# A change to a kernel

A Trainium2 kernel in raw Bass. Each change is traced through the code before it is run; then its result is given, and at the end why.

## The inputs

From the reference program:

~~~python
kernel_name = 'mk_metaformer_d2_conv_nchw96_d6ddd1'
~~~

The reference program's inputs, by name, type and shape:

~~~text
x: float32 [32, 96, 56, 56]
L0_conv_w_exp: float32 [576, 96]
L0_conv_g1: float32 [576]
L0_conv_b1: float32 [576]
L0_conv_m1: float32 [576]
L0_conv_v1: float32 [576]
L0_conv_w_dw: float32 [576, 1, 3, 3]
L0_conv_g2: float32 [576]
L0_conv_b2: float32 [576]
L0_conv_m2: float32 [576]
L0_conv_v2: float32 [576]
L0_conv_w_se1: float32 [24, 576]
L0_conv_b_se1: float32 [24]
L0_conv_w_se2: float32 [576, 24]
L0_conv_b_se2: float32 [576]
L0_conv_w_proj: float32 [96, 576]
L0_conv_g3: float32 [96]
L0_conv_b3: float32 [96]
L0_conv_m3: float32 [96]
L0_conv_v3: float32 [96]
L0_ffn_W1: float32 [384, 96]
L0_ffn_b1: float32 [384]
L0_ffn_W2: float32 [96, 384]
L0_ffn_b2: float32 [96]
L1_conv_w1: float32 [96, 96]
L1_conv_b1: float32 [96]
L1_conv_w21: float32 [96, 96]
L1_conv_b21: float32 [96]
L1_conv_w22: float32 [96, 96]
L1_conv_b22: float32 [96]
L1_conv_w3: float32 [96, 96]
L1_conv_b3: float32 [96]
L1_conv_gn1_w: float32 [96]
L1_conv_gn1_b: float32 [96]
L1_conv_gn2_w: float32 [96]
L1_conv_gn2_b: float32 [96]
L1_ffn_W1: float32 [384, 96]
L1_ffn_b1: float32 [384]
L1_ffn_W2: float32 [96, 384]
L1_ffn_b2: float32 [96]
~~~

## The kernel

This version passes the check below. Parts that the changes do not touch are left out, as marked.

~~~python
import concourse.bass as bass
from concourse import mybir
fp32, fp16, fp8, i32 = mybir.dt.float32, mybir.dt.float16, mybir.dt.float8e5, mybir.dt.int32
ALU = mybir.AluOpType
ACT = mybir.ActivationFunctionType
NIMG, C, HH, WW = 32, 96, 56, 56
NPOS = HH * WW
ROWS = 7
NT = HH // ROWS
TW = ROWS * WW
MID, SEH = 576, 24
NCH = MID // 128
CW = MID - NCH * 128
NCK = NCH + 1
NDV = NCH - 1
AHEAD = 2
PH = 4
UNITS, SLOTS = 3, 4
NGR = (MID - NDV * 128) // 32
PW = WW + 2
TAPS = 9
HALF = HH // 2
NTH = HALF // ROWS
QH = HALF // PH
EROWS = QH + 1
XROWS = PH * (2 * QH + 1)
HID, NHC = 4 * C, 4 * C // 128
GP = WW + 1
GLEN = (HH + 2) * GP + 2
SW = ROWS * GP
VR, VW = 32, NPOS // 32
VT = VR // NT
QUAD = 32
SEEDS, ITERS = 3, 3
NEWT = 3 * ITERS
RSQRT_SEED = float(0x5F3759DF - ITERS * (1 << 23) - (1 << 31))
EPS_BN, EPS_LNC, EPS_LNT, EPS_GN = 1e-3, 1e-6, 1e-5, 1e-5
EPS_B = (EPS_LNT, EPS_LNC, EPS_LNT)
RING = 3
NQ = C // 32
PERIOD = 10000
TIMES = {
    "SP": {
        "load_x": (1832,), "rstd_a": (4902,), "fetch_a": (4931, 5374, 5857, 5900, 6400, 6627, 6900, 6929),
        "save_s": (5677, 6677, 6723, 6855, 7082, 7091, 7815, 8098), "texp 0": (8799, 9304, 10303, 10366),
        "texp 1": (11310, 11671, 11721, 12321), "texp 2": (13348, 13418, 13488, 13551),
        "fetch_s": (17458, 17933, 18453, 18458, 18703, 18742, 19029, 19049), "rstd 0": (20616,),
        "fetch 0": (20784, 20831, 20837, 20843, 21157, 21301, 21302, 21694), "rstd 1": (22328,),
        "fetch 1": (23260, 23290, 23343, 23381, 23422, 23460, 23664, 24595),
        "shift": (24665, 24876, 24982, 25058, 25721, 25722, 26264, 26463), "rstd 2": (28520,),
        "fetch 2": (28558, 28645, 28683, 28721, 29544, 30077, 30293, 30355),
        "store": (30260, 30746, 30809, 30936, 31085, 31161, 31687, 31821)},
    "PE": {
        "center_a": (2930, 3375, 3666, 3845, 3961, 3995, 3996, 4332),
        "var_a": (3849, 3859, 3904, 4073, 4097, 4335, 4336, 4364),
        "expand 0": (4853, 5512, 6134, 6250, 6252, 6330, 6871, 7379), "texp 0": (6825, 7264, 9741, 9748),
        "expand 1": (9717, 9794, 10020, 10610, 10846, 11218, 11556, 11586),
        "tconv 0": (10144, 10175, 10366, 10439), "texp 1": (10623, 10774, 10855, 11064),
        "tconv 1": (11286, 12720, 12732, 12931),
        "expand 2": (11680, 11776, 11786, 11908, 12142, 12300, 12700, 13244),
        "texp 2": (12910, 12979, 13135, 13185), "tconv 2": (13285, 13293, 13549, 13565), "se1": (16104,),
        "se2": (16249,), "proj": (16959, 17245, 18111, 18371, 18743, 19027, 19118, 19481),
        "center 0": (17920, 18618, 18664, 18783, 19245, 19269, 19345, 19725),
        "var 0": (18224, 18950, 19026, 19276, 19320, 19439, 19788, 20048),
        "up 0": (20590, 20691, 20820, 20999, 21106, 21313, 21736, 21751),
        "down 0": (20895, 21070, 21285, 21468, 21775, 21812, 21914, 22130),
        "center 1": (21198, 21342, 21717, 21788, 21901, 22051, 22192, 22285),
        "var 1": (21301, 21882, 21898, 21969, 22002, 22247, 22316, 22492),
        "conv1": (23128, 23220, 23267, 23280, 23352, 23553, 23686, 23799), "gn 0": (23891,),
        "combo": (24379, 24390, 24475, 24764, 25147, 25452, 25664, 26125),
        "fold": (24412, 24606, 25058, 25389, 25481, 26025, 26580, 26807), "gn 1": (26897,), "gn_weights": (27054,),
        "conv3": (27269, 27378, 27421, 27431, 27445, 27554, 27627, 27656),
        "center 2": (27342, 27444, 27451, 27595, 27692, 27896, 27902, 28087),
        "var 2": (27561, 27593, 27629, 27662, 27904, 27977, 28134, 28192),
        "up 1": (28932, 29089, 29395, 29645, 29904, 29955, 30150, 30276),
        "down 1": (29306, 29371, 29844, 30061, 30210, 30287, 30534, 30893)},
    "ACT": {
        "center_a": (3485, 3805, 3930, 4351, 4378, 4548, 4596, 4650),
        "expand 0": (6378, 6780, 6997, 7100, 7119, 7160, 7222, 7725), "texp 0": (7251, 7299, 9535, 9633),
        "silu2 0": (9468, 11523), "expand 1": (9508, 9893, 9929, 10551, 10751, 11101, 11648, 11677),
        "tconv 0": (10085, 10155, 10238, 10511), "texp 1": (10563, 10604, 10929, 10941),
        "tconv 1": (11611, 12565, 12823, 13054),
        "expand 2": (11794, 11926, 12012, 12099, 12492, 12547, 12613, 13259),
        "texp 2": (12890, 12957, 13020, 13053), "tconv 2": (13317, 13414, 13522, 13740), "silu2 1": (13568, 15111),
        "silu2 2": (15691, 16435), "se1": (16781,), "se3": (17081,),
        "center 0": (18314, 18522, 18606, 18654, 18957, 19185, 19453, 19722),
        "up 0": (20539, 20595, 20669, 20760, 21031, 21664, 21674, 21954),
        "quant 0": (20620, 20725, 20935, 21087, 21665, 21874, 22049, 22110),
        "down 0": (20780, 20974, 21142, 21612, 21871, 21986, 22243, 22370),
        "center 1": (21062, 21527, 21699, 22036, 22103, 22330, 22481, 22487),
        "conv1": (23102, 23136, 23231, 23444, 23504, 23673, 23742, 23780), "gelu1": (24516, 24920, 24926, 24944),
        "combo": (25176, 25335, 25376, 25414, 25883, 26039, 26540, 26805),
        "fold": (25278, 25839, 25946, 26117, 26395, 26634, 27208, 27210),
        "center 2": (27415, 27791, 27840, 28151, 28221, 28266, 28312, 28313),
        "up 1": (28783, 28817, 29461, 29488, 29721, 29760, 29974, 30095),
        "quant 1": (28883, 29012, 29470, 29636, 29854, 30087, 30187, 30414),
        "down 1": (29201, 29327, 29696, 29841, 30089, 30260, 30503, 30688)},
    "DVE": {
        "rstd_a": (4562,), "norm_a": (4688, 5183, 5364, 5669, 5951, 6083, 6315, 6746),
        "dw 0 0": (7077, 7355, 7798, 7838, 8090, 8167, 8442, 8730, 9009),
        "dw 0 1": (9411, 9665, 9728, 9762, 10489, 10889, 11068, 11263, 11389),
        "dw 1 0": (11390, 11529, 11692, 11791, 11927, 12015, 12234, 12474, 12573),
        "dw 1 1": (12592, 12739, 12740, 12771, 12786, 12994, 13087, 13121, 13604),
        "dw 2 0": (13684, 13954, 14444, 14454, 14463, 14662, 14672, 14681, 14689),
        "dw 2 1": (14841, 14914, 14949, 15049, 15131, 15208, 15227, 15507, 15613), "se2": (16447,),
        "se3": (16491,), "x1": (17306, 17733, 18175, 18354, 18720, 18735, 19002, 19329), "rstd 0": (19808,),
        "norm 0": (20453, 20716, 20806, 20891, 20919, 21149, 21471, 21642),
        "quant 0": (20896, 20897, 21085, 21378, 21533, 21766, 21879, 22067),
        "add 0": (21271, 21379, 21500, 21592, 21878, 21940, 22330, 22364), "rstd 1": (22484,),
        "norm 1": (22762, 22770, 22800, 22914, 23023, 23172, 23762, 23773),
        "stats": (23021, 23252, 23434, 23633, 24011, 24040, 24050, 24211), "gn 0": (24236,),
        "sum": (25868, 26122, 26191, 26273, 26318, 26492, 26551, 26599), "gn 1": (26707,), "gn_weights": (27007,),
        "x2": (27258, 27377, 27481, 27586, 27684, 27745, 27801, 27916), "rstd 2": (28296,),
        "norm 2": (28378, 28562, 28718, 28794, 29241, 29352, 29799, 29815),
        "quant 1": (28495, 28955, 29252, 29541, 29770, 30051, 30060, 30369),
        "add 1": (29194, 29242, 30058, 30155, 30192, 30802, 30858, 31244)},
    "POOL": {
        "norm_a": (12718, 12775, 12862, 12887, 12912, 13053, 16342, 17167), "gn 0": (27816,)},
}
LEAD = {
    1: ("load_x", "center_a", "var_a", "rstd_a", "fetch_a", "norm_a", "save_s", "expand 0", "expand 1", "dw 0 0", "dw 0 1"),
    0: ("expand 2", "dw 1 0", "dw 1 1", "dw 2 0", "dw 2 1", "silu2 0", "silu2 1", "silu2 2", "texp 0", "texp 1",
        "texp 2", "tconv 0", "tconv 1", "tconv 2", "se1", "se2", "se3", "fetch_s", "proj", "x1", "center 0", "var 0",
        "rstd 0"),
    -2: ("fetch 2", "norm 2", "up 1", "quant 1", "down 1", "add 1", "store"),
}
WHOLE = ("load_x", "rstd_a", "rstd", "se1", "se2", "se3", "gn", "gn_weights")
USES_RING = ("center_a", "center", "expand", "texp", "tconv", "se1", "se2", "proj", "down", "fold")
def lead_of(family):
    return next((lead for lead, families in LEAD.items() if family in families), -1)
def timetable():
    plan = {engine: [] for engine in TIMES}
    for engine, families in TIMES.items():
        for family, times in families.items():
            name, *index = family.split()
            for t, time in enumerate(times):
                step = (name, *map(int, index)) if name in WHOLE else (name, *map(int, index), t)
                plan[engine] += [(PERIOD * m + time, m - lead_of(family), step) for m in range(NIMG)]
        plan[engine].sort()
    return plan
def with_banks():
    plan = timetable()
    read_at = {(i, step): time for engine in ("DVE", "ACT") for time, i, step in plan[engine]
               if engine == "ACT" or step[0] in ("x1", "se2")}
    last = {bank: None for bank in range(RING)}
    free = {bank: bank - PERIOD * NIMG for bank in range(RING)}
    sums = {}
    bank_of = {}
    out = {"PE": []}
    for _, i, step in plan["PE"]:
        bank = prev = None
        if step[0] in USES_RING:
            bank = min(free, key=lambda b: free[b])
            prev = last[bank]
            last[bank] = (step, i)
            reader = ("x1", step[1]) if step[0] == "proj" else step
            bank_of[i, reader] = bank
            free[bank] = read_at[i, reader]
        elif step[0] in ("var", "var_a") and step[-1] == 0:
# ... lines 160 to 166 left out
def program(nc, x, w, out, s_dram, var_dram):
    sb = nc.alloc_sbuf_tensor
    XFULL = [sb(f"x{n}", [128, NPOS], fp32) for n in range(2)]
    X = [buf[0:C, :] for buf in XFULL]
    XCA = sb("xc_a", [128, XROWS * WW], fp32)
    Hm = [sb(f"mid{n}", [128, PW * PW], fp32) for n in range(2)]
    ACC0 = [sb(f"conv0_{n}", [128, HALF * WW], fp32) for n in range(3)]
    ACC = [None] + [sb(f"conv{k}", [128, NPOS], fp32) for k in range(1, NCH)]
    ACC4 = sb("conv4", [128, HALF * WW], fp32)
    EB = sb("phases", [128, SLOTS, EROWS * PW], fp32)
    FB = sb("phases_on", [128, SLOTS, QH * PW], fp32)
    SQA = [sb(f"sq_a{n}", [128, TW], fp32) for n in range(2)]
    RA = [sb(f"r_a{n}", [C, TW], fp32) for n in range(2)]
    XN8 = [sb(f"xn8_{n}", [128, TW], fp8) for n in range(2)]
    XC0 = sb("xc_0", [C, NPOS], fp32)
    GFULL = sb("g", [128, GLEN], fp32)
    G = GFULL[0:C, :]
    XCB = G[:, 0:NPOS]
    SH = [sb(f"shifted{n}", [128, 4, SW], fp32) for n in range(2)]
    n16, n8 = NHC * TW, NHC * TW // 2
    HB = sb("hidden", [128, n16 + n8], fp32)
# ... lines 188 to 192 left out
    T = [buf[:, 0:NQ * TW].rearrange("p (m n) -> p m n", m=NQ) for buf in (T0, HB)]
    Y2 = [sb(f"ffn_out{n}", [C, TW], fp16) for n in range(2)]
    SQB = [sb(f"sq_b{n}", [128, TW], fp32) for n in range(2)]
    RB = [sb(f"r_b{n}", [C, TW], fp32) for n in range(2)]
    WEXP = sb("w_exp", [128, MID], fp32)
    BN = sb("bn", [128, 4, NCK], fp32)
    SCB = sb("bn_affine", [128, 2, NCK], fp32)
    WDW = sb("w_dw", [128, NDV, TAPS], fp32)
    WT = sb("w_phase", [128, NGR * 3 * 2], fp32)
    BSE2 = sb("b_se2", [128, NCK], fp32)
    WP = sb("w_proj", [128, NCK + 1, C], fp32)
    WPS = sb("w_proj_gated", [128, NCK + 1, C], fp32)
    SE1 = sb("w_se1", [128, NCK, SEH], fp32)
    SE2 = XFULL[0][C:C + SEH, 0:NCK * 128]
    BSE1 = XFULL[0][C:C + SEH, NCK * 128:NCK * 128 + 1]
    S1 = XFULL[0][C:C + SEH, NCK * 128 + 1:NCK * 128 + 2]
    BN3 = sb("bn3", [C, 4], fp32)
    B3 = sb("bn3_bias", [C, 1], fp32)
    TWZ = sb("w_toeplitz", [128, NGR * 3 * 2, 32], fp32)
    CEN = sb("centering", [128, C], fp32)
    MEAN = sb("mean_w", [C, C], fp32)
    ROW = sb("row_select", [128, NT - 1 + QUAD], fp32)
    WL1 = sb("w_l1", [128, 4, C], fp32)
    VL1 = sb("v_l1", [C, 8], fp32)
    WC = sb("w_combo", [128, 2, C], fp32)
    FOLD = sb("fold", [128, 32], fp32)
    W3S = sb("w3_scaled", [128, C], fp32)
    W1Q = sb("w1_q", [128, 2, HID], fp8)
    W2Q = sb("w2_q", [128, 2, NHC, C], fp8)
    B1Q = sb("b1_q", [128, 2, NHC], fp32)
    B2Q = sb("b2_q", [C, 2], fp32)
    SUMS = sb("pool_sums", [128, 2 * NDV + PH * UNITS], fp32)
    GATE = sb("gate", [128, 3, NCK], fp32)
    V = {th: sb(f"var_{th}", [VT * QUAD, VW], fp32) for th in "ab"}
    Y = {th: sb(f"rstd_{th}", [VT * QUAD, VW], fp32) for th in "ab"}
    TMP = {th: sb(f"newton_{th}", [VT * QUAD, VW], fp32) for th in "ab"}
    ST = sb("bn_stats", [C, NT, 6], fp32)
    GN = sb("gn_small", [C, 12], fp32)
    AG_M, AG_V, MU, DV, EV, GV, GY, GT, GA, GC, GM, B3C = range(12)
    ring = [nc.alloc_psum_tensor(f"bank{n}", [128, 512], fp32) for n in range(RING)]
    small_a, small_b = (nc.alloc_psum_tensor(f"sums_{th}", [128, 512], fp32) for th in "ab")
    PB = nc.alloc_psum_tensor("b_banks", [128, 3, 512], fp32)
    VPS = {"a": small_a[:, 0:VW], "c": small_a[:, 128:128 + VW], "b": small_b[:, 0:VW]}
    GNP = small_b[0:C, 400:404]
    names = """rows_cleared weights_loaded late_loaded constants_ready setup_dve setup_pool
        x_loaded centered_a squared_a varsummed_a seed_a rstd_a rstd_stored_a normed_a xplus_a s_stored
        expanded activated1 convolved activated2 t_expanded t_activated t_copied t_convolved t_activated2
        se_matmul se_scalar se_vector projected layer0_done
        centered_c squared_c varsummed_c seed_c rstd_c rstd_stored_c
        centered_b squared_b varsummed_b seed_b rstd_b rstd_stored_b normed_b
        up_done up_evacuated biased quantised down_done down_evacuated down_biased ffn_added
        conv1_done conv1_evacuated stats_done gn_vector gn_matmul gn_rstd gn_affine g_padded gelu1_done
        combos_done gelus_done folded z_stored w3_scaled conv3_done conv3_added""".split()
    sem = {n: nc.alloc_semaphore(n) for n in names}
    rstd_loaded = {th: [nc.alloc_semaphore(f"rstd_loaded_{th}{n}") for n in range(2)] for th in "ab"}
    s_loaded = [nc.alloc_semaphore(f"s_loaded{n}") for n in range(2)]
    shifted = [nc.alloc_semaphore(f"shifted{n}") for n in range(2)]
    stored = [nc.alloc_semaphore(f"stored{t}") for t in range(NT)]
    N_EXP = NDV * NT
    N_TE, N_TC = UNITS * SLOTS, UNITS * PH
    N_COPY = 2 * SLOTS
    N_DW = NDV * 2 * TAPS
    N_SHIFT = 5
    GN_V, GN_P = 7, 3
    def at(count):
        return max(count, 0)
    def tile(buf, t, p=C):
        return buf[0:p, t * TW:(t + 1) * TW]
    def conv(k, h, parity):
        return ACC[k][:, h * HALF * WW:(h + 1) * HALF * WW] if k else ACC0[2 if h else parity][:, :]
    def xc_tile(t, p=C):
        return XCA[0:p, WW + t * TW:WW + (t + 1) * TW]
    def xc_phase(s, h):
        return XCA[:, :].rearrange("p (q s w) -> p s q w", s=PH, w=WW)[:, s, QH * h:QH * h + EROWS, :]
    def slot_of(u, p):
        return (p, u) if u < 2 else (SLOTS + p % 2, p // 2)
    def phase_rows(buf, p, q, c):
        return buf[:, p, :].rearrange("p (q w) -> p q w", w=PW)[:, 0:q, c:c + WW]
    def conv_rows(u, r):
        half = conv(NDV, u, 0) if u < 2 else ACC4[:, :]
        return half.rearrange("p (q r w) -> p r q w", r=PH, w=WW)[:, r, :, :]
    def mid_rows(n, r, rows, c=1):
        return Hm[n][:, :].rearrange("p (h w) -> p h w", w=PW)[:, r:r + rows, c:c + WW]
    def g_rows(r, rows):
        a = (r + 1) * GP + 1
        return G[:, a:a + rows * GP].rearrange("p (h w) -> p h w", w=GP)[:, :, 0:WW]
    def g_pads():
        return G[:, 2 * GP:2 * GP + HH * GP].rearrange("p (h w) -> p h w", w=GP)[:, :, 0:1]
    def rows(ap):
        return ap.rearrange("p (h w) -> p h w", w=WW)
    def wait_sums(pe, prev):
        if prev is None:
            return
        (name, *a), i = prev
        if name == "var_a":
            pe.wait_ge(sem["seed_a"], at(3 * (i + 1) + 1))
        elif a[0] == 0:
            pe.wait_ge(sem["seed_c"], at(3 * i + 1))
        else:
            pe.wait_ge(sem["seed_b"], at(3 * (2 * (i - 1) + a[0] - 1) + 1))
    def wait_bank(pe, prev):
        if prev is None:
            return
        (name, *a), i = prev
        if name == "center_a":
            pe.wait_ge(sem["squared_a"], at(NT * (i + 1) + a[0] + 1))
        elif name == "center":
            L, t = a
            pe.wait_ge(sem["squared_b" if L else "squared_c"], at(NT * (2 * (i - 1) + L - 1 if L else i) + t + 1))
        elif name == "expand":
            k, t = a
            pe.wait_ge(sem["activated1"], at(N_EXP * (i + (k < AHEAD)) + NT * k + t + 1))
        elif name == "texp":
            pe.wait_ge(sem["t_activated"], at(N_TE * i + SLOTS * a[0] + a[1] + 1))
        elif name == "tconv":
            pe.wait_ge(sem["t_activated2"], at(N_TC * i + PH * a[0] + a[1] + 1))
        elif name == "down":
            pe.wait_ge(sem["down_evacuated"], at(NT * (2 * (i - 1 - a[0]) + a[0]) + a[1] + 1))
        elif name == "fold":
            pe.wait_ge(sem["z_stored"], at(NT * (i - 1) + a[0] + 1))
        elif name == "se1":
            pe.wait_ge(sem["se_scalar"], at(2 * i + 1))
        elif name == "se2":
            pe.wait_ge(sem["se_vector"], at(3 * i + 1))
        elif name == "proj":
            pe.wait_ge(sem["layer0_done"], at(NT * i + a[0] + 1))
    def vector_newton(y, v, tmp, s, base):
        n = 0
        for it in range(ITERS):
            if n:
                nc.vector.wait_ge(sem[s], at(base + n))
            nc.vector.scalar_tensor_tensor(out=tmp, in0=y, scalar=float(4 ** (ITERS - it)), in1=y,
                                           op0=ALU.mult, op1=ALU.mult).then_inc(sem[s], 1)
            nc.vector.wait_ge(sem[s], at(base + n + 1))
            nc.vector.tensor_tensor(tmp, tmp, v, ALU.mult).then_inc(sem[s], 1)
            nc.vector.wait_ge(sem[s], at(base + n + 2))
            nc.vector.scalar_tensor_tensor(out=y, in0=tmp, scalar=-3.0, in1=y,
                                           op0=ALU.add, op1=ALU.mult).then_inc(sem[s], 1)
            n += 3
    def vector_seed(y, v, s, base):
        nc.vector.wait_ge(sem[s], at(base + 1))
        nc.vector.tensor_scalar(y.bitcast(i32), v.bitcast(i32), 1, None, ALU.logical_shift_right)\
            .then_inc(sem[s], 1)
        nc.vector.wait_ge(sem[s], at(base + 2))
        nc.vector.tensor_scalar(y.bitcast(i32), y.bitcast(i32), -1.0, RSQRT_SEED, ALU.mult, ALU.add)\
            .then_inc(sem[s], 1)
    def sync_steps(sp):
        def rstd_out(th, bufs, count):
            sp.wait_ge(sem[f"rstd_{th}"], at(NEWT * count))
            dram = var_dram[th]
            slices = dram.rearrange("(t j c) -> j t c", t=NT, j=VT)
            for j in range(VT):
                sp.dma_start(slices[j, :, :], Y[bufs][QUAD * j:QUAD * j + NT, :])\
                    .then_inc(sem[f"rstd_stored_{th}"], 16)
        def rstd_in(row, t, stored_rows, buf, normed, norm_before):
            if t == 0:
                sp.wait_ge(sem[f"rstd_stored_{row}"], at(16 * VT * stored_rows))
            sp.wait_ge(sem[normed], at(norm_before))
            sp.dma_start(buf[:, :], var_dram[row][t * TW:(t + 1) * TW].partition_broadcast(C))\
                .then_inc(rstd_loaded["a" if row == "a" else "b"][t % 2], 16)
        for i, (name, *arg), _, _ in plan["SP"]:
            a, b, e, n, parity = i, i - 1, i - 2, i + 1, i % 2
            XA, XB = X[parity], X[1 - parity]
            has_next = n < NIMG
            if name == "load_x":
                for t in range(NT):
                    sp.wait_ge(stored[t], at(16 * b))
                if n == 1:
                    sp.wait_ge(sem["constants_ready"], 1)
                sp.dma_start(XA[:, :], x[n, :, :]).then_inc(sem["x_loaded"], 16)
            elif name == "rstd_a":
                sp.wait_ge(sem["normed_a"], at(NT * n))
                rstd_out("a", "a", n + 1)
                sp.wait_ge(sem["layer0_done"], at(NT * a))
            elif name == "fetch_a":
                t = arg[0]
                rstd_in("a", t, n + 1, RA[t % 2], "normed_a", NT * n + t - 1 if t >= 2 else 0)
            elif name == "save_s":
                store_s(sp, n, arg[0], XA)
            elif name == "rstd":
                L = arg[0]
                if L == 0:
                    sp.wait_ge(sem["normed_b"], at(NT * (3 * a - 2)))
                    rstd_out("c", "a", a + 1)
                else:
                    sp.wait_ge(sem["normed_b"], at(NT * (3 * b + 2 * (L - 1))))
                    rstd_out("b", "b", 2 * b + L)
            elif name == "fetch":
                L, t = arg
                m = e if L == 2 else b
                rstd_in("b" if L else "c", t, 2 * m + L if L else m + 1, RB[t % 2], "normed_b",
                        NT * (3 * m + L) + t - 1)
            elif name == "texp":
                u, p = arg
                sp.wait_ge(sem["t_activated"], at(N_TE * a + SLOTS * u + p + 1))
                sp.dma_start(FB[0:64, p, :], EB[64:128, p, 0:QH * PW]).then_inc(sem["t_copied"], 16)
                sp.dma_start(FB[64:128, p, :], EB[0:64, p, PW:EROWS * PW]).then_inc(sem["t_copied"], 16)
            elif name == "shift":
                t = arg[0]
                if t == 0:
                    sp.wait_ge(sem["g_padded"], at(3 * (b + 1)))
                sp.wait_ge(sem["gelu1_done"], at(NT // 2 * b + min((ROWS * t + ROWS) // (2 * ROWS) + 1, NT // 2)))
                sp.wait_ge(sem["combos_done"], at(NQ * (NT * b + t - 1)))
                a0 = (ROWS * t + 1) * GP + 1
                buf = SH[t % 2]
                sp.dma_start(buf[32:64, :, :], G[32:64, a0:a0 + SW].unsqueeze(1).to_broadcast([32, 4, SW]))\
                    .then_inc(shifted[t % 2], 16)
                for g, d in ((0, -1), (2, 1)):
                    sp.dma_start(buf[32 * g:32 * g + 32, 0, :], G[32 * g:32 * g + 32, a0 - d:a0 - d + SW])\
                        .then_inc(shifted[t % 2], 16)
                    src = bass.AP(tensor=GFULL, offset=32 * g * GLEN + a0 - d * GP - d,
                                  ap=[[GLEN, 32], [d, 3], [1, SW]])
                    sp.dma_start(buf[32 * g:32 * g + 32, 1:4, :], src).then_inc(shifted[t % 2], 16)
            elif name == "fetch_s":
                t = arg[0]
                if t == 0:
                    sp.wait_ge(sem["s_stored"], at(16 * NT * (a + 1)))
                    if has_next:
                        sp.wait_ge(sem["normed_a"], at(NT * (n + 1)))
                load_s(sp, a, t)
            elif name == "store":
                t = arg[0]
                sp.wait_ge(sem["ffn_added"], at(2 * NT * e + NT + t + 1))
                sp.dma_start(out[e, :, t * TW:(t + 1) * TW], tile(XA, t)).then_inc(stored[t], 16)
    def store_s(sp, n, t, XA):
        sp.wait_ge(sem["xplus_a"], at(NT * n + t + 1))
        sp.dma_start(s_dram[n, :, t * TW:(t + 1) * TW], tile(XA, t)).then_inc(sem["s_stored"], 16)
    def load_s(sp, a, t):
        sp.wait_ge(sem["layer0_done"], at(NT * a + t - 1 if t >= 2 else 0))
        sp.dma_start(RA[t % 2][:, :], s_dram[a, :, t * TW:(t + 1) * TW]).then_inc(s_loaded[t % 2], 16)
    def tensor_steps(pe):
        mm = nc.tensor.matmul
        def columns(o, weights, x, start=True, stop=True):
            for j in range(0, weights.shape[-1], QUAD):
                last = mm(o[j:j + QUAD, :], weights[:, j:j + QUAD], x, start=start, stop=stop)
            return last
        def var_rows(th, t, sq):
            row = ROW[:, NT - 1 - t:NT - 1 - t + QUAD]
            for j in range(VT):
                last = mm(VPS[th][QUAD * j:QUAD * j + QUAD, :], row, sq[:, j * VW:(j + 1) * VW],
                          start=(t == 0), stop=(t == NT - 1))
            last.then_inc(sem[f"varsummed_{th}"], 1)
        for i, (name, *arg), bank, prev in plan["PE"]:
            a, b, e, n, parity = i, i - 1, i - 2, i + 1, i % 2
            XA, XB = X[parity], X[1 - parity]
            if name == "center_a":
                t = arg[0]
                if t == 0:
                    pe.wait_ge(sem["x_loaded"], at(16 * (n + 1)))
                wait_bank(pe, prev)
                columns(ring[bank][0:C, 0:TW], CEN[:, :], tile(XFULL[parity], t, 128))\
                    .then_inc(sem["centered_a"], 1)
            elif name == "var_a":
                t = arg[0]
                if t == 0:
                    wait_sums(pe, prev)
                pe.wait_ge(sem["squared_a"], at(NT * n + t + 1))
                var_rows("a", t, SQA[t % 2])
            elif name == "expand":
                k, t = arg
                pe.wait_ge(sem["normed_a"], at(NT * (n if k < AHEAD else a) + t + 1))
                wait_bank(pe, prev)
                columns(ring[bank][:, 0:TW], WEXP[:, 128 * k:128 * k + 128], xc_tile(t, 128))\
                    .then_inc(sem["expanded"], 1)
            elif name == "texp":
                u, p = arg
                group, h = slot_of(u, p)
                pe.wait_ge(sem["normed_a"], at(NT * a + (NT if h else NTH + 1)))
                wait_bank(pe, prev)
                m0 = NDV * 128 + 32 * group
                for q in range(PH):
                    last = mm(ring[bank][32 * q:32 * q + 32, 0:EROWS * WW], WEXP[:, m0:m0 + 32], xc_phase(q, h),
                              start=True, stop=True)
                last.then_inc(sem["t_expanded"], 1)
            elif name == "tconv":
                u, r = arg
                if r == 0:
                    pe.wait_ge(sem["t_activated"], at(N_TE * a + SLOTS * (u + 1)))
                elif r == 2:
                    pe.wait_ge(sem["t_copied"], at(16 * N_COPY * (UNITS * a + u + 1)))
                wait_bank(pe, prev)
                for dx in range(3):
                    for p in range(SLOTS):
                        g = slot_of(u, p)[0]
                        last = mm(ring[bank][32 * p:32 * p + 32, 0:TW], TWZ[:, (3 * g + dx) * 2 + r % 2, :],
                                  phase_rows(EB if r < 2 else FB, p, QH, dx), start=(dx == 0), stop=(dx == 2))
                last.then_inc(sem["t_convolved"], 1)
            elif name == "se1":
# ... lines 481 to 493 left out
            elif name == "proj":
# ... lines 495 to 499 left out
                for k in range(NCH):
                    columns(o, WPS[:, k, :], tile(conv(k, t // NTH, parity), t % NTH, 128), start=(k == 0), stop=False)
                columns(o, WPS[:, NCH + t // NTH, :], tile(ACC4, t % NTH, 128), start=False, stop=True)\
                    .then_inc(sem["projected"], 1)
            elif name == "center":
# ... lines 505 to 511 left out
                wait_bank(pe, prev)
                columns(ring[bank][0:C, 0:TW], CEN[:, :], tile(XFULL[1 - parity if L else parity], t, 128))\
                    .then_inc(sem["centered_b" if L else "centered_c"], 1)
            elif name == "var":
# ... lines 516 to 541 left out
            elif name == "conv1":
# ... lines 543 to 546 left out
                elif t >= 3:
                    pe.wait_ge(sem["conv1_evacuated"], at(NT * b + t - 2))
                columns(PB[0:C, t % 3, 0:TW], WL1[:, 0, :], tile(GFULL, t, 128))\
                    .then_inc(sem["conv1_done"], 1)
            elif name == "gn":
                q = 2 * b + arg[0]
                for n_, col in ((1, AG_M), (4, EV)):
# ... lines 554 to 580 left out
            elif name == "conv3":
# ... lines 582 to 585 left out
                if t >= 3:
                    pe.wait_ge(sem["conv3_added"], at(NT * b + t - 2))
                columns(PB[0:C, t % 3, 0:TW], W3S[:, :], tile(GFULL, t, 128))\
                    .then_inc(sem["conv3_done"], 1)
    def scalar_steps(act):
        f = nc.scalar.activation
        def center_out(src, xc, sq, s):
            f(xc, src, ACT.Copy)
            f(sq, src, ACT.Square).then_inc(sem[s], 1)
        for i, (name, *arg), bank, _ in plan["ACT"]:
            a, b, e, n, parity = i, i - 1, i - 2, i + 1, i % 2
            has_next = n < NIMG
            if name == "center_a":
                t = arg[0]
                if t == 0:
                    act.wait_ge(sem["expanded"], at(N_EXP * n))
                    act.wait_ge(sem["t_expanded"], at(N_TE * n))
                    act.wait_ge(sem["varsummed_c"], at(NT * a))
                    act.wait_ge(sem["xplus_a"], at(NT * n))
                act.wait_ge(sem["varsummed_a"], at(NT * n + t - 1))
                act.wait_ge(sem["centered_a"], at(NT * n + t + 1))
                center_out(ring[bank][0:C, 0:TW], xc_tile(t), SQA[t % 2][0:C, :], "squared_a")
            elif name == "expand":
                k, t = arg
# ... lines 610 to 646 left out
            elif name == "center":
                L, t = arg
                o = ring[bank][0:C, 0:TW]
                if L == 0:
                    if t == 0 and has_next:
                        act.wait_ge(sem["varsummed_a"], at(NT * (n + 1)))
                    act.wait_ge(sem["normed_b"], at(NT * 3 * (a - 1) + t + 1))
                    act.wait_ge(sem["varsummed_c"], at(NT * a + t - 1))
                    act.wait_ge(sem["centered_c"], at(NT * a + t + 1))
                    center_out(o, tile(XC0, t), SQA[t % 2][0:C, :], "squared_c")
                else:
                    q = 2 * b + L - 1
# ... lines 659 to 661 left out
                    act.wait_ge(sem["centered_b"], at(NT * q + t + 1))
                    center_out(o, tile(XCB, t), SQB[t % 2][0:C, :], "squared_b")
            elif name == "up":
                g, t = arg
# ... lines 666 to 701 left out
            elif name == "fold":
                t = arg[0]
                act.wait_ge(sem["folded"], at(NT * b + t + 1))
                f(tile(XCB, t), ring[bank][0:C, 0:TW], ACT.Copy).then_inc(sem["z_stored"], 1)
    def vector_steps(dve):
        v = nc.vector
        def seed(th, q, eps, bufs):
            dve.wait_ge(sem[f"varsummed_{th}"], at(NT * (q + 1)))
            dve.wait_ge(sem[f"rstd_{th}"], at(NEWT * q))
            dve.wait_ge(sem[f"rstd_stored_{th}"], at(16 * VT * q))
            s = f"seed_{th}"
            v.tensor_scalar(V[bufs][:, :], VPS[th], 1.0 / C, eps, ALU.mult, ALU.add).then_inc(sem[s], 1)
            vector_seed(Y[bufs][:, :], V[bufs][:, :], s, 3 * q)
            dve.wait_ge(sem[s], at(3 * (q + 1)))
            vector_newton(Y[bufs][:, :], V[bufs][:, :], TMP[bufs][:, :], f"rstd_{th}", NEWT * q)
        for i, (name, *arg), bank, _ in plan["DVE"]:
            a, b, e, n, parity = i, i - 1, i - 2, i + 1, i % 2
            XA, XB = X[parity], X[1 - parity]
            has_next = n < NIMG
            if name == "rstd_a":
                dve.wait_ge(sem["rstd_stored_c"], at(16 * VT * a))
                seed("a", n, EPS_LNC, "a")
            elif name == "norm_a":
                t = arg[0]
                dve.wait_ge(rstd_loaded["a"][t % 2], at(16 * (NT // 2 * n + t // 2 + 1)))
                v.tensor_tensor(xc_tile(t), xc_tile(t), RA[t % 2][:, :], ALU.mult)\
                    .then_inc(sem["normed_a"], 1)
            elif name == "dw":
                k, h, j = arg
# ... lines 731 to 757 left out
            elif name == "x1":
                t = arg[0]
                if t == 0 and has_next:
                    dve.wait_ge(sem["s_stored"], at(16 * NT * (n + 1)))
                if not has_next:
                    dve.wait_ge(stored[t], at(16 * (a - 1)))
                dve.wait_ge(s_loaded[t % 2], at(16 * (NT // 2 * a + t // 2 + 1)))
                dve.wait_ge(sem["projected"], at(NT * a + t + 1))
                v.scalar_tensor_tensor(out=tile(XA, t), in0=ring[bank][0:C, 0:TW], scalar=B3[:, :],
                                       in1=RA[t % 2][:, :], op0=ALU.add, op1=ALU.add)\
                    .then_inc(sem["layer0_done"], 1)
            elif name == "rstd":
                L = arg[0]
                if L == 0:
                    if has_next:
                        dve.wait_ge(sem["rstd_stored_a"], at(16 * VT * (n + 1)))
                    seed("c", a, EPS_LNT, "a")
                else:
                    seed("b", 2 * b + L - 1, EPS_B[L], "b")
            elif name == "norm":
# ... lines 778 to 780 left out
                if L == 1:
                    v.tensor_tensor(tile(XCB, t), tile(XCB, t), RB[t % 2][:, :], ALU.mult)\
                        .then_inc(sem["normed_b"], 1)
                else:
                    dve.wait_ge(sem["up_done"], at(NT * (2 * m + L // 2) + t - 1))
                    v.tensor_tensor(XN8[t % 2][0:C, :], tile(XCB if L else XC0, t), RB[t % 2][:, :], ALU.mult,
                                    saturate=False).then_inc(sem["normed_b"], 1)
            elif name == "quant":
# ... lines 789 to 795 left out
            elif name == "add":
# ... lines 797 to 801 left out
                dve.wait_ge(sem["down_biased"], at(q + 1))
                v.tensor_tensor(tile(XA if g else XB, t), tile(XA if g else XB, t), Y2[t % 2][:, :], ALU.add)\
                    .then_inc(sem["ffn_added"], 1)
            elif name == "stats":
                t = arg[0]
                dve.wait_ge(sem["conv1_evacuated"], at(NT * b + t + 1))
                v.bn_stats(ST[:, t, :], g_rows(ROWS * t, ROWS)).then_inc(sem["stats_done"], 1)
            elif name == "gn":
                g = arg[0]
                q = 2 * b + g
                base = GN_V * q
                def col(c):
                    return GN[:, c:c + 1]
                def chained(k, ins):
                    ins.then_inc(sem["gn_vector"], 1)
                    dve.wait_ge(sem["gn_vector"], at(base + k))
# ... lines 818 to 833 left out
                dve.wait_ge(sem["gn_rstd"], at(NEWT * (q + 1)))
                gain = VL1[:, 4 + 2 * g:5 + 2 * g]
                offset = VL1[:, 5 + 2 * g:6 + 2 * g]
                v.tensor_tensor(col(GA), col(GY), gain, ALU.mult).then_inc(sem["gn_affine"], 1)
                dve.wait_ge(sem["gn_affine"], at(GN_P * q + 1))
                v.tensor_tensor(col(GT), col(GA), col(MU), ALU.mult).then_inc(sem["gn_affine"], 1)
                dve.wait_ge(sem["gn_affine"], at(GN_P * q + 2))
                v.tensor_tensor(col(GC), offset, col(GT), ALU.subtract).then_inc(sem["gn_affine"], 1)
            elif name == "gn_weights":
                dve.wait_ge(sem["gn_affine"], at(GN_P * (2 * b + 2)))
                v.tensor_scalar(W3S[0:C, :], WL1[0:C, 3, :], GN[:, GA:GA + 1], None, ALU.mult)\
                    .then_inc(sem["w3_scaled"], 1)
                dve.wait_ge(sem["gn_matmul"], at(5 * (b + 1)))
                v.tensor_tensor(GN[:, B3C:B3C + 1], GNP[:, 2:3], VL1[:, 3:4], ALU.add)\
                    .then_inc(sem["w3_scaled"], 1)
            elif name == "sum":
                t = arg[0]
                dve.wait_ge(sem["z_stored"], at(NT * b + t + 1))
                v.bn_stats(ST[:, t, :], tile(XCB, t)).then_inc(sem["stats_done"], 1)
            elif name == "x2":
                t = arg[0]
                dve.wait_ge(sem["conv3_done"], at(NT * b + t + 1))
                v.scalar_tensor_tensor(out=tile(XB, t), in0=PB[0:C, t % 3, 0:TW], scalar=GN[:, B3C:B3C + 1],
                                       in1=tile(XB, t), op0=ALU.add, op1=ALU.add)\
                    .then_inc(sem["conv3_added"], 1)
    def gpsimd_steps(pool):
        g = nc.gpsimd
        for i, (name, *arg), _, _ in plan["POOL"]:
            a, b, e, n, parity = i, i - 1, i - 2, i + 1, i % 2
            XA, XB = X[parity], X[1 - parity]
            if name == "gn" and arg[0] == 0:
                pool.wait_ge(sem["conv1_done"], at(NT * (b + 1)))
                g.memset(g_pads(), 0.0).then_inc(sem["g_padded"], 1)
                g.memset(G[:, 0:GP + 1], 0.0).then_inc(sem["g_padded"], 1)
                g.memset(G[:, GLEN - GP - 1:], 0.0).then_inc(sem["g_padded"], 1)
            elif name == "norm_a":
                t = arg[0]
                pool.wait_ge(sem["normed_a"], at(NT * n + t + 1))
                g.tensor_tensor(tile(XA, t), tile(XA, t), xc_tile(t), ALU.add).then_inc(sem["xplus_a"], 1)
    w1_raw = X[0][:, 0:2 * HID].rearrange("p (f n) -> p f n", f=2)
    w2_raw = ACC0[0][:, 0:2 * NHC * C].rearrange("p (f c n) -> p f c n", f=2, c=NHC)
    bn3_rows = ACC0[0][:, 600:600 + 2 * C]
    b1_raw = ACC0[0][:, 1000:1000 + 2 * NHC].rearrange("p (f c) -> p f c", f=2)
    b2_raw = X[0][:, 1000:1002]
    ident = ACC[1][:, 0:128]
    bn1_rows = ACC[3][0:C + 1, 0:4 * MID]
    gain1, offset1, mean1, var1 = (bn1_rows[:, MID * n:MID * n + MID] for n in range(4))
    root1, tmp1 = (ACC[1][0:C + 1, MID * n + 128:MID * n + MID + 128] for n in range(2))
    loads = [(WEXP[0:C, :], w["w_exp"]), (bn1_rows, w["bn1"].partition_broadcast(C + 1)), (WT[:, :], w["w_phase"]), (BN[:, :, :], w["bn"]), (WDW[:, :, :], w["w_dw"]),
             (BSE2[:, :], w["b_se2"]), (WP[:, 0:NCK, :], w["w_proj"]), (SE1[:, :, :], w["w_se1"]),
             (SE2, w["w_se2"]), (BSE1, w["b_se1"]), (BN3[:, :], w["bn3"]),
             (bn3_rows, w["bn3_gv"].partition_broadcast(128)), (WL1[0:C, :, :], w["w_l1"]),
             (VL1[:, :], w["v_l1"]), (WC[0:C + 1, :, :], w["w_combo"]), (w1_raw, w["w1"]), (w2_raw, w["w2"]), (b1_raw, w["b1"]),
             (b2_raw, w["b2"])]
    n_pool_setup = 9
    rv, ry, rt = (ACC[2][:, 256 * n:256 * n + NCK + 1 + C] for n in range(3))
    q8_tmp = Q8[0][:, 0, 0:2 * NHC]
    q8_tmp2 = Q8[1][0:C, 0, 0:2]
    def setup_vector(dve):
        v = nc.vector
        count = [0]
        def then(ins):
            count[0] += 1
            ins.then_inc(sem["setup_dve"], 1)
            dve.wait_ge(sem["setup_dve"], count[0])
        for buf in (*XFULL, *SQA, *SQB, *XN8, *SH, WEXP, CEN, WL1, WC, W3S, W1Q):
            then(v.memset(buf[(slice(C, 128),) + (slice(None),) * (len(buf.shape) - 1)], 0.0))
        v.memset(rv, 1.0).then_inc(sem["rows_cleared"], 1)
        dve.wait_ge(sem["rows_cleared"], 1)
        dve.wait_ge(sem["weights_loaded"], 16 * len(loads))
        then(v.tensor_scalar(rv[:, 0:NCK], BN[:, 3, :], 1.0, EPS_BN, ALU.mult, ALU.add))
        then(v.tensor_scalar(rv[0:C, NCK:NCK + 1], BN3[:, 3:4], 1.0, EPS_BN, ALU.mult, ALU.add))
        then(v.tensor_scalar(rv[:, NCK + 1:], bn3_rows[:, C:2 * C], 1.0, EPS_BN, ALU.mult, ALU.add))
        then(v.tensor_scalar(var1, var1, 1.0, EPS_BN, ALU.mult, ALU.add))
        for x, y, t in ((rv, ry, rt), (var1, root1, tmp1)):
            then(v.tensor_scalar(y.bitcast(i32), x.bitcast(i32), 1, None, ALU.logical_shift_right))
            then(v.tensor_scalar(y.bitcast(i32), y.bitcast(i32), -1.0, float(0x5F3759DF), ALU.mult, ALU.add))
            for _ in range(3):
                then(v.tensor_tensor(t, y, y, ALU.mult))
# ... lines 913 to 948 left out
        then(v.tensor_copy(q8_tmp2, b2_raw, saturate=False))
        v.tensor_copy(B2Q[:, :], q8_tmp2).then_inc(sem["constants_ready"], 1)
        dve.wait_ge(sem["constants_ready"], 1)
    def setup_gpsimd(pool):
        g = nc.gpsimd
        g.memset(CEN[0:C, :], -1.0 / C).then_inc(sem["setup_pool"], 1)
        g.memset(ident, 0.0).then_inc(sem["setup_pool"], 1)
        pool.wait_ge(sem["setup_pool"], 2)
        g.affine_select(out=CEN[0:C, :], in_=CEN[0:C, :], compare_op=ALU.not_equal, fill=1.0 - 1.0 / C,
                        base=0, pattern=[[-1, C]], channel_multiplier=1).then_inc(sem["setup_pool"], 1)
# ... lines 959 to 964 left out
        g.memset(Hm[1][:, :], 0.0).then_inc(sem["setup_pool"], 1)
        pool.wait_ge(sem["setup_pool"], n_pool_setup)
        g.memset(ROW[0:C, NT - 1:NT], 1.0).then_inc(sem["late_loaded"], 1)
        pool.wait_ge(sem["late_loaded"], 1)
    plan = with_banks()
    with nc.Block() as block:
        @block.sync
        def _(sp):
            sp.wait_ge(sem["rows_cleared"], 1)
            for dst, src in loads:
                sp.dma_start(dst, src).then_inc(sem["weights_loaded"], 16)
            sync_steps(sp)
            for t in range(NT):
                sp.wait_ge(stored[t], 16 * NIMG)
        @block.gpsimd
        def _(pool):
            setup_gpsimd(pool)
            pool.wait_ge(sem["constants_ready"], 1)
            gpsimd_steps(pool)
        @block.vector
        def _(dve):
            setup_vector(dve)
            dve.wait_ge(sem["late_loaded"], 1)
            vector_steps(dve)
        @block.scalar
        def _(act):
            act.wait_ge(sem["constants_ready"], 1)
            act.wait_ge(sem["late_loaded"], 1)
            scalar_steps(act)
        @block.tensor
        def _(pe):
            pe.wait_ge(sem["constants_ready"], 1)
            pe.wait_ge(sem["late_loaded"], 1)
            tensor_steps(pe)
def kernel(**inputs):
# ... lines 1000 to 1003 left out
    def chunks(v):
        full = v[:NCH * 128].reshape(NCH, 128, *v.shape[1:])
        last = np.concatenate([v[NCH * 128:]] * 2)[None]
        return np.ascontiguousarray(np.moveaxis(np.concatenate([full, last]), 0, 1))
    def phases(v):
        t = np.zeros((PH, 32, NGR, 3, 2), np.float32)
        taps = v.reshape(NGR, 32, 3, 3).transpose(1, 0, 2, 3)
        for r in range(2):
            for dy in range(3):
                t[r + dy, :, :, :, r] = taps[:, :, dy, :]
        return t.reshape(128, NGR * 3 * 2)
# ... lines 1015 to 1040 left out
    ap = {n: nc.dram_tensor(f"in_{n}", v.shape, fp32, kind="ExternalInput").ap() for n, v in arrays.items()}
    out = nc.dram_tensor("out", (NIMG, C, NPOS), fp32, kind="ExternalOutput").ap()
    s_dram = nc.dram_tensor("x_plus_norm", (NIMG, C, NPOS), fp32).ap()
    var_dram = {th: nc.dram_tensor(f"rstd_row_{th}", (NPOS,), fp32).ap() for th in "abc"}
# ... lines 1045 to 1048 left out
~~~

## The check

Each version is built for the chip and then run in the instruction-level simulator with its race detector on. The run must end, and the outputs must be finite and agree with the reference within bounds. A version can fail by a data race, a semaphore race, a deadlock, NaN or inf, wrong values, a read of memory that it has not written, or a refusal by the build. The simulator fills memory that was never written with NaN and refuses most reads of bytes that still belong to an earlier tile. The race detector takes semaphore waits and drains, with what follows from them, as order. Queue order serves between TensorE's matmuls and transposes, except in the row-tile case below; on another engine it does not order a compute instruction's write after an earlier compute instruction's read, whatever the distance. It also counts as data races, when nothing orders them, two engines on one PSUM bank and 32-partition quadrant, reads included; two matmuls from different row tiles of one tiling mode into one bank and quadrant; and two Pool instructions in which different Q7 cores both read or both write the same 16 partitions, the cores being counted from each operand's start partition. A wait on an engine's compute instruction covers its earlier compute instructions. Most reads of SBUF or PSUM bytes last written under another tensor's name are refused, padding included.

## Change 1, to the kernel above

~~~diff
--- before.py
+++ after.py
@@ -41,7 +41,7 @@
 PERIOD = 10000
 TIMES = {
     "SP": {
-        "load_x": (1832,), "rstd_a": (4902,), "fetch_a": (4931, 5374, 5857, 5900, 6400, 6627, 6900, 6929),
+        "rstd_a": (4902,), "fetch_a": (4931, 5374, 5857, 5900, 6400, 6627, 6900, 6929),
         "save_s": (5677, 6677, 6723, 6855, 7082, 7091, 7815, 8098), "texp 0": (8799, 9304, 10303, 10366),
         "texp 1": (11310, 11671, 11721, 12321), "texp 2": (13348, 13418, 13488, 13551),
         "fetch_s": (17458, 17933, 18453, 18458, 18703, 18742, 19029, 19049), "rstd 0": (20616,),
@@ -115,7 +115,8 @@
         "quant 1": (28495, 28955, 29252, 29541, 29770, 30051, 30060, 30369),
         "add 1": (29194, 29242, 30058, 30155, 30192, 30802, 30858, 31244)},
     "POOL": {
-        "norm_a": (12718, 12775, 12862, 12887, 12912, 13053, 16342, 17167), "gn 0": (27816,)},
+        "norm_a": (12718, 12775, 12862, 12887, 12912, 13053, 16342, 17167), "gn 0": (27816,),
+        "load_x": (1832,)},
 }
 LEAD = {
     1: ("load_x", "center_a", "var_a", "rstd_a", "fetch_a", "norm_a", "save_s", "expand 0", "expand 1", "dw 0 0", "dw 0 1"),
@@ -354,13 +355,7 @@
             a, b, e, n, parity = i, i - 1, i - 2, i + 1, i % 2
             XA, XB = X[parity], X[1 - parity]
             has_next = n < NIMG
-            if name == "load_x":
-                for t in range(NT):
-                    sp.wait_ge(stored[t], at(16 * b))
-                if n == 1:
-                    sp.wait_ge(sem["constants_ready"], 1)
-                sp.dma_start(XA[:, :], x[n, :, :]).then_inc(sem["x_loaded"], 16)
-            elif name == "rstd_a":
+            if name == "rstd_a":
                 sp.wait_ge(sem["normed_a"], at(NT * n))
                 rstd_out("a", "a", n + 1)
                 sp.wait_ge(sem["layer0_done"], at(NT * a))
@@ -870,6 +865,12 @@
                 t = arg[0]
                 pool.wait_ge(sem["normed_a"], at(NT * n + t + 1))
                 g.tensor_tensor(tile(XA, t), tile(XA, t), xc_tile(t), ALU.add).then_inc(sem["xplus_a"], 1)
+            elif name == "load_x":
+                for t in range(NT):
+                    pool.wait_ge(stored[t], at(16 * b))
+                if n == 1:
+                    pool.wait_ge(sem["constants_ready"], 1)
+                g.dma_start(XA[:, :], x[n, :, :]).then_inc(sem["x_loaded"], 16)
     w1_raw = X[0][:, 0:2 * HID].rearrange("p (f n) -> p f n", f=2)
     w2_raw = ACC0[0][:, 0:2 * NHC * C].rearrange("p (f c n) -> p f c n", f=2, c=NHC)
     bn3_rows = ACC0[0][:, 600:600 + 2 * C]
~~~

### Trace

1. The diff, hunk by hunk.
 - Hunk 1 takes `"load_x": (1832,)` out of `TIMES["SP"]`.
 - Hunk 2 adds `"load_x": (1832,)` to `TIMES["POOL"]`; the lead stays 1.
 - Hunk 3 removes the SP branch: the waits on `stored[t]`, the `constants_ready` wait for image 1, and the DMA into `XA` with `x_loaded` += 16.
 - Hunk 4 adds the same branch to `gpsimd_steps`, with `pool` waiting and `g.dma_start` issuing. Touched: X[0], X[1], `stored`, `x_loaded`, `constants_ready`.

2. Operand legality. The DMA moves fp32 DRAM `x[n]`, 96 by 3136, into fp32 `X[parity]`, with no cast and no PSUM. The Trainium skill lists plain DMAs issued from GpSimd as SWDGE. `g` and `XA` exist in `gpsimd_steps`. For SWDGE all 16 engines post +1, so 16 remains the full count. No build objection is visible.

3. The new POOL order. An entry has time 10000·m + time, and lead 1 gives i = m − 1, so n = m. Sorted: load_x 0 (1832), load_x 1 (11832), norm_a 0 (12718 to 17167), load_x 2 (21832), norm_a 1 (22718 to 27167), gn 0 for image 0 (27816), load_x 3 (31832), norm_a 2 (32718 onward), gn 0 for image 1 (37816). In the middle: norm_a n−2, gn 0 for n−3, load_x n, norm_a n−1. The last load is load_x 31 at 311832.

4. Setup bytes. Can load_x 1 overwrite `w1_raw` or `b2_raw` in X[0]? Image n goes to X[(n−1)%2], so image 0 goes to X[1] and image 1 to X[0]. The Pool block has `pool.wait_ge(sem["constants_ready"], 1)` before `gpsimd_steps(pool)`, so both loads follow the vector setup. That wait survives the removal on SP.

5. The waits before load_x 1. Here i = 0 and b = −1: `at(16 * b)` is 0, and the eight `stored[t]` waits pass at once. `constants_ready` was already waited for. For load_x 0, b = −2 and the waits are also 0. On POOL the two DMAs are therefore issued back to back, with nothing between them.

6. Can the wait on `x_loaded` be met by the wrong load? PE runs `pe.wait_ge(sem["x_loaded"], at(16 * (n + 1)))`, which for image 0 is 16. Both DMAs increment `x_loaded` by 16, in sixteen separate +1 writes each. The Trainium skill's DMA page says that two DMAs in flight on one semaphore can let the wait pass before the first has landed, since early completions of the second fill the count, and that one queue does not order completions. Nine from load 0 and seven from load 1 make 16 while parts of X[1] are still unwritten by load 0.

7. Was this closed before? On SP the entries after load_x 0 were rstd_a 0 (4902), the fetches and the saves, all before load_x 1 (11832). rstd_a 0 has `sp.wait_ge(sem[f"rstd_{th}"], at(NEWT * count))`, whose value follows from center_a 0, and so from PE's wait on `x_loaded` ≥ 16. On POOL no such entry precedes load_x 1: norm_a 0 comes after it. The suspicion stands: different increments can meet the wait for 16, and center_a 0 then has no sure order after the write of X[1].

8. Load_x 2 writes X[1], with b = 0 and zero waits on `stored`. Who still reads X[1]? save_s 0 does: `store_s(sp, n, t, XA)` waits on `xplus_a` ≥ t + 1 and copies tile t to `s_dram`. POOL has just made `xplus_a` with norm_a 0, then issues load_x 2 with no wait on `s_stored`. Formerly SP passed fetch_s 0 (17458), which waits `s_stored` ≥ 128, before load_x 2 (21832). That order went with the move, so load_x 2 can overwrite tiles that save_s 0 is still reading. This is a data race, reached later than step 6.

9. Load_x 3, the first with a real wait: i = 2, b = 1, `stored[t]` ≥ 16 for t = 0 to 7. Those come from store of image 0 on SP, times 30260 to 31821. Which SP steps precede it? save_s 2 stands at 25677 to 28098. It waits `xplus_a` ≥ 17, which comes from norm_a 2, t = 0, on POOL at 32718, behind load_x 3 at 31832.

10. That closes a cycle: POOL's load_x 3 waits for store 0; SP's store 0 is behind save_s 2; save_s 2 waits for norm_a 2; norm_a 2 is behind load_x 3. Only norm_a increments `xplus_a` in the printed code, and the POOL sequence has no other route. The run cannot end even if the earlier faults do no harm. In the old version load_x 3 was on SP after store 0, and POOL was free to run norm_a 2.

11. Other users of `stored`. The x1 wait in the last image, `stored[t]` ≥ 16·30, and the final SP waits of 16·32 are untouched. Pool neighbours: the norm_a instructions around a load touch X through `g.tensor_tensor`. norm_a 0 writes X[1] just before load_x 2 writes it, with no wait on `xplus_a` between them on POOL; this is a second missing order in the same place as step 8.

12. Left-out lines: parts of `with_banks` and the setups. The printed `plan["POOL"]` use and `plan[engine].sort()` fix the POOL order unless an unseen line changes it; the hidden lines are not guessed at.

13. Weighing. Three faults follow: the semaphore race on `x_loaded` at the first two loads, the X[1] race at load_x 2, and the cycle at load_x 3. All three are missing or circular orders in the program itself, so none depends on a lucky schedule. The first is met at PE's very first wait on `x_loaded`, long before the cycle, and the race detector is on during the run. The forecast is a semaphore race, with a deadlock as the alternative should the detector let the first loads through.

Verdict before the run: it fails with a semaphore race (chance of passing: 2 in 100).

### Result

The version failed with a semaphore race.

~~~text
SemaphoreRace: PE (I-43927) waits for semaphore $106 x_loaded >= 16, which can be met by Pool (I-7659) (incremented it to 16) and also by Pool (I-7669) (incremented it to 32): on hardware the wait may pass after either.
~~~

## Trying a fix

Step 6 found it: I-7659 is load_x 0 (`x_loaded` to 16), I-7669 is load_x 1 (to 32), and I-43927 is PE's first wait for 16. The repair also supplies the orders that steps 8 to 11 miss, with load_x still on POOL.

~~~diff
--- before.py
+++ after.py
@@ -117,5 +117,5 @@
     "POOL": {
         "norm_a": (12718, 12775, 12862, 12887, 12912, 13053, 16342, 17167), "gn 0": (27816,),
-        "load_x": (1832,)},
+        "load_x": (7500,)},
 }
 LEAD = {
@@ -871,4 +871,5 @@
                 if n == 1:
                     pool.wait_ge(sem["constants_ready"], 1)
+                pool.wait_ge(sem["s_stored"], at(16 * NT * n))
                 g.dma_start(XA[:, :], x[n, :, :]).then_inc(sem["x_loaded"], 16)
     w1_raw = X[0][:, 0:2 * HID].rearrange("p (f n) -> p f n", f=2)
~~~

Time 7500 puts load n after norm_a n−1, whose `normed_a` wait follows PE's wait on `x_loaded`, and breaks the cycle at load_x 3. The wait `s_stored` ≥ 128·n covers saves 0 to n−1; save n needs the later norm_a n. A risk is gn 0 of image n−2 standing behind load n, but its shift comes after store n−3 on SP. Unseen lines leave some doubt. Chance of passing: 87 in 100.

The patched version passed the check.

The pass confirms that both hunks together close the race while `load_x` stays on POOL; neither hunk ran alone, and the patched version was not run on a chip. It cures the fault. It adds an order that the reported race does not ask for: load_x 1 writes X[0], yet now waits until save_s 0, which reads X[1], has landed. Pool's inner `constants_ready` wait is redundant but harmless.

## Why change 1 failed

The rule comes from the Trainium skill's DMA page: a GpSimd DMA's increment of 16 is sixteen separate completions, so a later DMA in flight can fill the count before the earlier one has landed. Where the wait counts a DMA's increment, as here, an uncounted increment is safe only when ordered after the wait or after the counted increments. SP's `rstd_a` wait gave that order before. A chip could read stale X[1]; the harm is real.

The trace in hindsight. Steps 6 and 7 decided it: the target of 16, two loads back to back, and the SP entries that used to separate them. Step 7's list of those entries is incomplete: the four texp 0 entries and the first three of texp 1 (11310, 11671, 11721) also stood before load_x 1. The order by `rstd_a` does not change.

The failing run settles the semaphore race only. The overwrite of X[1] by load_x 2 (steps 8 and 11) and the cycle at load_x 3 (steps 9 and 10) were never reported; by the printed lines both hold. The patched version has neither: load_x 2 waits for `s_stored` ≥ 256, and norm_a 2 stands before load_x 3 on POOL.

The new wait depends on the new time. With `load_x` left at 1832, load_x 1 would wait for save_s 0, which waits for norm_a 0 behind it on POOL. With the new time alone, no wait before load_x 2 would count the saves of image 0. The fetches of image 1, which norm_a 1 needs, stand behind those saves on SP, and in one ring a later write comes after an earlier read; but that orders only the rings that both DMAs use.

Step 12 names left-out lines in `with_banks`; the POOL order leans on them little, since `plan[engine].sort()` is printed.

To carry over. When a DMA moves to another engine's queue, list the waits and entries that the old queue passed before each issue. Check that in the new program each later increment of a shared count is ordered after the wait or after the increments that the wait counts, that the buffer's readers and earlier writers are done, and that nothing those waits need stands behind the DMA on the new queue.
